# A change to a kernel

A Trainium2 kernel in Tile for eight cores. Each change is traced through the code before it is run; then its result is given, and at the end why.

## The inputs

From the reference program:

~~~python
kernel_name = 'mk_adaln_d1_jaxref_r8_7ec6e3'
~~~

The reference program's inputs, by name, type and shape, before any split over the cores:

~~~text
L0_attn_hidden_states: bfloat16 [4, 1024, 256]
L0_attn_W_qkv: bfloat16 [256, 8192]
L0_attn_W_z: bfloat16 [256, 4096]
L0_attn_W_b: bfloat16 [256, 32]
L0_attn_W_a: bfloat16 [256, 32]
L0_attn_conv_w: bfloat16 [8192, 4]
L0_attn_conv_b: bfloat16 [8192]
L0_attn_dt_bias: bfloat16 [32]
L0_attn_A_log: bfloat16 [32]
L0_attn_norm_gamma: bfloat16 [128]
L0_attn_W_out: bfloat16 [4096, 256]
L0_ffn_w_gate_up: bfloat16 [2048, 256]
L0_ffn_w_down: bfloat16 [256, 1024]
L0_c: bfloat16 [4, 256]
L0_wmod: bfloat16 [256, 1536]
~~~

## The kernel

This version passes the check below. Parts that the changes do not touch are left out, as marked.

~~~python
import concourse.bass as bass
from concourse import mybir
from concourse.kernels.custom_comms import collective
BF = mybir.dt.bfloat16
F32 = mybir.dt.float32
A = mybir.AluOpType
F = mybir.ActivationFunctionType
BIG = 30000.0
NH = 16
NC = 8
def input_shard_spec():
    b = ("core_a", "core_b")
    return {
        "L0_attn_hidden_states": (b, None, None),
        "L0_c": (b, None),
        "L0_attn_W_z": (None, "hbm"),
        "L0_attn_W_b": (None, "hbm"),
        "L0_attn_W_a": (None, "hbm"),
        "L0_attn_W_out": ("hbm", None),
        "L0_attn_dt_bias": ("hbm",),
        "L0_attn_A_log": ("hbm",),
    }
def kernel(tc, ins, outs):
    nc = tc.nc
    V, S, G, T, D = nc.vector, nc.scalar, nc.gpsimd, nc.tensor, nc.sync
    half = nc.sync.partition_id() % 2
    x_d, c_d = ins["L0_attn_hidden_states"], ins["L0_c"]
    wqkv, cw, cb = ins["L0_attn_W_qkv"], ins["L0_attn_conv_w"], ins["L0_attn_conv_b"]
    part_d = nc.dram_tensor("part_d", [1024, 256], BF)
    red_d = nc.dram_tensor("red_d", [512, 256], BF)
    fin_d = nc.dram_tensor("fin_d", [512, 256], BF)
    all_d = nc.dram_tensor("all_d", [4096, 256], BF)
    import contextlib
    with contextlib.ExitStack() as es:
        pool = lambda name, bufs=1, **k: es.enter_context(tc.tile_pool(name=name, bufs=bufs, **k))
        cp = pool("const")
        dr = pool("dr", 1, space=bass.MemoryType.DRAM)
        drp = pool("drp", 2, space=bass.MemoryType.DRAM)
        ps = pool("ps", 2, space=bass.MemoryType.PSUM)
        PSN = {"x": 3, "b": 2, "y": 2}
        def psum(tag, dt=F32, cols=512):
            return ps.tile([128, cols], dt, name=tag, tag=tag, bufs=PSN[tag])
        nwp = pool("nw")
        I32 = mybir.dt.int32
        def rsqrt(out, x, n):
            t = nwp.tile([128, 32], I32, name="nw_t", bufs=2)
            u = nwp.tile([128, 32], F32, name="nw_u", bufs=2)
            V.tensor_scalar(t[:, 0:n], x.bitcast(I32), 1, None, A.logical_shift_right)
            V.tensor_scalar(t[:, 0:n], t[:, 0:n], -1.0, 1597463007.0, A.mult, A.add)
            y = t[:, 0:n].bitcast(F32)
            for it in range(3):
                V.tensor_tensor(u[:, 0:n], y, y, A.mult)
                V.scalar_tensor_tensor(u[:, 0:n], u[:, 0:n], -0.5, x, A.mult, A.mult)
                V.scalar_tensor_tensor(out if it == 2 else y, u[:, 0:n], 1.5, y, A.add, A.mult)
        def weave(*items):
            live = [[g, float(n), 0, bg] for g, n, bg in [(i + (False,))[:3] for i in items]]
            while any(not l[3] for l in live):
                l = min(live, key=lambda l: (l[2] + 1) / l[1])
                try:
                    next(l[0])
                    l[2] += 1
                except StopIteration:
                    live.remove(l)
        def chain(*gens):
            for g in gens:
                yield from g
        ident = cp.tile([128, 128], BF, name="ident")
        ident_f = cp.tile([128, 128], F32, name="ident_f")
        upper = cp.tile([128, 128], BF, name="upper")
        ones_b = cp.tile([128, 128], BF, name="ones_b")
        cbv = cp.tile([128, 128], BF, name="cbv")
        onehot = lambda c: ident[:, c:c + 1].to_broadcast([128, 128])
        TT = [cp.tile([128, NH, 128], BF, name=f"TT{i}") for i in range(2)]
        WS = [cp.tile([128, NH, 128], BF, name=f"W{i}") for i in range(2)]
        mask16 = cp.tile([128, 4, 16], BF, name="mask16")
        Y0 = [cp.tile([128, 8, 4, 32], BF, name=f"Y0_{i}") for i in range(2)]
        Yd = [cp.tile([128, 576], BF, name=f"Yd_{i}") for i in range(2)]
        Y2d = cp.tile([128, 576], BF, name="Y2d")
        rnP = cp.tile([128, 128], F32, name="rnP")
        rstP = cp.tile([128, 128], F32, name="rstP")
        ssb = ps.tile([128, 512], F32, name="ssb", tag="ss", bufs=1)
        e_d = [dr.tile([128, NH, 128], BF, name=f"e_d{n}") for n in range(NC)]
        cT = cp.tile([128, 2], BF, name="cT")
        wqk = cp.tile([128, 2, 2048], BF, name="wqk")
        wv = cp.tile([128, 2, 2048], BF, name="wv")
        wz = cp.tile([128, 2, 2048], BF, name="wz")
        wout = cp.tile([128, NH, 256], BF, name="wout")
        cwf = cp.tile([128, 32, 4], F32, name="cwf")
        cbqf = cp.tile([128, 16], F32, name="cbqf")
        hT = cp.tile([128, 2, 1027], BF, name="hT")
        modc = cp.tile([128, 4, 2], F32, name="modc")
        gbB = cp.tile([128, 256], BF, name="gbB")
        tails = cp.tile([128, 32, 3], BF, name="tails")
        diag = cp.tile([128, 64, 128], BF, name="diag")
        diagv = cp.tile([128, 64, 128], BF, name="diagv")
        gamC = cp.tile([128, 128], F32, name="gamC")
        dj = cp.tile([128, 128], BF, name="dj")
        rows_d = dr.tile([128, 4, 2, 128], BF, name="rows_d")
        expg_d = dr.tile([128, 128], BF, name="expg_d")
        es2 = contextlib.ExitStack()
        stg = es2.enter_context(tc.tile_pool(name="stg", bufs=2))
        QK, VT, AT, PT, KT, RQ, D2, OG = {}, {}, {}, {}, {}, {}, {}, {}
        def proj_raw(w, t, t0, s):
            dst = stg.tile([128, 2, 259], BF, name="raw", bufs=4)
            pr = psum("y")
            for j in range(2):
                for k in range(2):
                    T.matmul(pr[:, 256 * j:256 * j + 256], lhsT=w[:, k, (t + j) * 128:(t + j) * 128 + 128],
                             rhs=hT[:, k, 3 + s * 256:3 + s * 256 + 256], start=(k == 0), stop=(k == 1))
            tl = tails[:, t0 + t:t0 + t + 2, :]
            G.tensor_copy(dst[:, :, 0:3], tl)
            S.copy(dst[:, :, 3:259], pr[:].rearrange("p (a b) -> p a b", a=2))
            if s < 3:
                G.tensor_copy(tl, dst[:, :, 256:259])
            return dst
        def proj_qk(s):
            qk = stg.tile([128, 16, 256], BF, name="qk", bufs=3)
            QK[s] = qk
            raws = {}
            def conv(t):
                pc = psum("y")
                for j in range(2):
                    for i in range(4):
                        T.matmul(pc[:, 256 * j:256 * j + 256], lhsT=diag[:, 4 * (t + j) + i, :], rhs=raws[t][:, j, 3 - i:259 - i], start=(i == 0), stop=(i == 3))
                for j in range(2):
                    S.activation(qk[:, t + j, :], pc[:, 256 * j:256 * j + 256], F.Silu, bias=cbqf[:, t + j:t + j + 1])
            def norm(t):
                sq = stg.tile([128, 2, 256], BF, name="sqk", bufs=1)
                V.tensor_tensor(sq[:], qk[:, t:t + 2, :], qk[:, t:t + 2, :], A.mult)
                for j in range(2):
                    for cc in range(2):
                        c0 = 64 + cc * 16 + t + j
                        T.matmul(ssb[:, c0:c0 + 1], lhsT=sq[:, j, cc * 128:cc * 128 + 128], rhs=ones_b[:, 0:1], start=True, stop=True)
            for t in range(0, 20, 2):
                if t < 16:
                    raws[t] = proj_raw(wqk, t, 0, s)
                    yield
                if s == 0 and t < 16:
                    for i in range(8):
                        V.tensor_scalar(diag[:, 4 * t + i, :], ident[:], cwf[:, t + i // 4, i % 4:i % 4 + 1], None, A.mult)
                if 2 <= t <= 16:
                    conv(t - 2)
                    yield
                if t >= 4:
                    norm(t - 4)
            yield
            rn0 = stg.tile([128, 2, 16], F32, name="rn0", bufs=1)
            rn1 = stg.tile([128, 2, 16], F32, name="rn1", bufs=1)
            rq = stg.tile([128, 2, 2, 8], F32, name="rq", bufs=3)
            RQ[s] = rq
            pn = ssb[:, 64:96].rearrange("p (a b) -> p a b", a=2)
            V.tensor_scalar(rn0[:, :, 0:8], pn[:, :, 0:8], 128.0, 128e-6, A.mult, A.add)
            V.tensor_scalar(rn0[:, :, 8:16], pn[:, :, 8:16], 1e-6, None, A.add)
            rsqrt(rn1[:].rearrange("p a b -> p (a b)"), rn0[:].rearrange("p a b -> p (a b)"), 32)
            V.tensor_copy(rq[:, 0, :, :], rn1[:, :, 0:8])
            V.tensor_tensor(rq[:, 1, :, :], rn1[:, :, 0:8], rn1[:, :, 0:8], A.mult)
            V.tensor_copy(rnP[:, 0:16].rearrange("p (a b) -> p a b", a=2), rn1[:, :, 8:16])
            yield
            prt = ssb[:, 128:256]
            T.transpose(prt, rnP[:], ident_f[:])
            rT = stg.tile([128, 128], BF, name="rT", bufs=1)
            V.tensor_copy(rT[:], prt)
            yield
            for cc in range(2):
                for t in range(0, 8, 4):
                    pb = psum("y")
                    for j in range(4):
                        T.matmul(pb[:, j * 128:j * 128 + 128], lhsT=onehot(cc * 8 + t + j), rhs=rT[:], start=True, stop=True)
                    kk = qk[:, 8 + t:12 + t, cc * 128:cc * 128 + 128]
                    V.tensor_tensor(kk, kk, pb[:].rearrange("p (a b) -> p a b", a=4), A.mult)
                    yield
        with tc.tile_pool(name="setup", bufs=1) as sp:
            cbq = sp.tile([128, 16], BF, name="cbq")
            ones_f = sp.tile([128, 128], F32, name="ones_f")
            upper_f = sp.tile([128, 128], F32, name="upper_f")
            mask_t = sp.tile([128, 64], F32, name="mask_t")
            mask_u = sp.tile([128, 64], F32, name="mask_u")
            mask_big = sp.tile([128, 128], BF, name="mask_big")
            wab = sp.tile([128, 2, 32], BF, name="wab")
            cwq = sp.tile([128, 32, 4], BF, name="cwq")
            gam = sp.tile([128, 1], BF, name="gam")
            gamf = sp.tile([128, 1], F32, name="gamf")
            dtb = sp.tile([128, NH], BF, name="dtb")
            alb = sp.tile([128, NH], BF, name="alb")
            wmod = sp.tile([128, 2, 1536], BF, name="wmod")
            xt = sp.tile([128, 8, 256], BF, name="xt")
            D.dma_start(out=cT[:], in_=c_d[0:1, :].rearrange("o (k p) -> p (o k)", p=128))
            S.dma_start(out=xt[:], in_=x_d[0, :, :].rearrange("(t p) d -> p t d", p=128))
            D.dma_start(out=wmod[:], in_=ins["L0_wmod"][:, :].rearrange("(k p) n -> p k n", p=128))
            for j in range(2):
                D.dma_start(out=wqk[:, :, 1024 * j:1024 * j + 1024],
                            in_=wqkv[:, bass.ds(half * 1024 + 2048 * j, 1024)].rearrange("(k p) n -> p k n", p=128))
                D.dma_start(out=cwq[:, 8 * j:8 * j + 8, :],
                            in_=cw[bass.ds(half * 1024 + 2048 * j, 1024), :].rearrange("(t p) k -> p t k", p=128))
                D.dma_start(out=cbq[:, 8 * j:8 * j + 8],
                            in_=cb[bass.ds(half * 1024 + 2048 * j, 1024)].rearrange("(t p) -> p t", p=128))
            S.dma_start(out=wab[:, :, 0:16], in_=ins["L0_attn_W_a"][:, :].rearrange("(k p) n -> p k n", p=128))
            S.dma_start(out=wab[:, :, 16:32], in_=ins["L0_attn_W_b"][:, :].rearrange("(k p) n -> p k n", p=128))
            S.dma_start(out=dtb[:], in_=ins["L0_attn_dt_bias"][:].unsqueeze(0).to_broadcast([128, NH]))
            S.dma_start(out=alb[:], in_=ins["L0_attn_A_log"][:].unsqueeze(0).to_broadcast([128, NH]))
            S.dma_start(out=gam[:], in_=ins["L0_attn_norm_gamma"][:].unsqueeze(1))
            D.dma_start(out=cwq[:, 16:32, :], in_=cw[bass.ds(half * 2048 + 4096, 2048), :].rearrange("(t p) k -> p t k", p=128))
            D.dma_start(out=wv[:], in_=wqkv[:, bass.ds(half * 2048 + 4096, 2048)].rearrange("(k p) n -> p k n", p=128))
            D.dma_start(out=wout[:], in_=ins["L0_attn_W_out"][:, :].rearrange("(h p) n -> p h n", p=128))
            D.dma_start(out=wz[:], in_=ins["L0_attn_W_z"][:, :].rearrange("(k p) n -> p k n", p=128))
            G.memset(ones_f[:], 1.0)
            G.affine_select(out=ident_f[:], in_=ones_f[:], pattern=[[-1, 128]], compare_op=A.is_equal, fill=0.0, base=0, channel_multiplier=1)
# ... lines 208 to 211 left out
            for t in (tails, rnP, rstP, *Y0, *Yd, Y2d):
                G.memset(t[:], 0.0)
            V.tensor_copy(ident[:], ident_f[:])
            V.tensor_copy(upper[:], upper_f[:])
            V.memset(ones_b[:], 1.0)
            V.memset(hT[:, :, 0:3], 0.0)
            V.memset(cbv[:], 0.0)
            D.dma_start(out=cbv[0:16, :], in_=cb[bass.ds(half * 2048 + 4096, 2048)].rearrange("(h c) -> h c", c=128))
            V.tensor_scalar(mask_big[:], upper[:], BIG, -BIG, A.mult, A.add)
            for el, er in (TT, WS):
                V.tensor_copy(el[:], ident[:].unsqueeze(1).to_broadcast([128, NH, 128]))
                V.tensor_copy(er[:], mask_big[:].unsqueeze(1).to_broadcast([128, NH, 128]))
            sc = sp.tile([128, 2], BF, name="sc")
            S.activation(sc[:], cT[:], F.Silu)
            scb = sp.tile([128, 2, 128], BF, name="scb")
            V.tensor_copy(scb[:], sc[:].unsqueeze(2).to_broadcast([128, 2, 128]))
            st = sp.tile([128, 8, 6], F32, name="st")
            mv = sp.tile([128, 8, 2], F32, name="mv")
            rs = sp.tile([128, 8], F32, name="rs")
            rs0 = sp.tile([128, 8], F32, name="rs0")
            for t in range(8):
                V.bn_stats(st[:, t, :], xt[:, t, :])
                V.bn_aggr(mv[:, t, :], st[:, t, :])
            V.tensor_scalar(rs0[:], mv[:, :, 1], 1e-5, None, A.add)
            rsqrt(rs[:], rs0[:], 8)
            pm = psum("x")
            for m, blk in enumerate((0, 1, 3, 4)):
                for k2 in range(2):
                    col = m * 2 + k2
                    for k in range(2):
                        T.matmul(pm[:, col:col + 1], lhsT=wmod[:, k, blk * 256 + k2 * 128: blk * 256 + k2 * 128 + 128], rhs=sc[:, k:k + 1],
                                 start=(k == 0), stop=(k == 1))
            V.tensor_copy(modc[:].rearrange("p a b -> p (a b)"), pm[:, 0:8])
            V.tensor_scalar(modc[:, 1, :], modc[:, 1, :], 1.0, None, A.add)
            V.tensor_scalar(modc[:, 3, :], modc[:, 3, :], 1.0, None, A.add)
            xn = sp.tile([128, 8, 256], BF, name="xn")
# ... lines 248 to 259 left out
            def gates():
# ... lines 261 to 265 left out
                ab = sp.tile([128, 8, 32], F32, name="ab")
# ... lines 267 to 269 left out
                eA = sp.tile([128, NH], F32, name="eA")
                yield
                S.activation(eA[:], alb[:], F.Exp)
                ax = sp.tile([128, 8, 32], F32, name="ax")
# ... lines 274 to 278 left out
                gg = sp.tile([128, 8, NH], F32, name="gg")
# ... lines 280 to 286 left out
                Gt = sp.tile([128, 128], F32, name="Gt")
                Ct = sp.tile([128, 128], F32, name="Ct")
                lb = sp.tile([128, 8, NH], F32, name="lb")
# ... lines 290 to 293 left out
                djf = sp.tile([128, 128], F32, name="djf")
# ... lines 295 to 300 left out
                rows = sp.tile([128, 4, 2, 128], BF, name="rows")
# ... lines 302 to 306 left out
                expg = sp.tile([128, 128], BF, name="expg")
# ... lines 308 to 315 left out
                g0 = sp.tile([128, 512], F32, name="g0")
                g1 = sp.tile([128, 512], F32, name="g1")
# ... lines 318 to 325 left out
                ga5 = sp.tile([128, 256], F32, name="ga5")
# ... lines 327 to 333 left out
        w1 = es2.enter_context(tc.tile_pool(name="w1", bufs=2))
        So = w1.tile([128, NH, 128], BF, name="Sst", bufs=1)
        def decay(ns):
            for n in ns:
# ... lines 338 to 340 left out
                et = stg.tile([128, NH, 128], BF, name="pP", bufs=4)
# ... lines 342 to 350 left out
        def proj_v(s):
            if s not in VT:
                VT[s] = [stg.tile([128, NH, 128], BF, name="vt", bufs=3) for _ in range(2)]
            vt = VT[s]
            rv = {}
            def conv(q, cc):
                pv = psum("y")
                for j in range(4):
                    r = rv[2 * q + j // 2]
                    T.matmul(pv[:, j * 128:j * 128 + 128], lhsT=onehot(4 * q + j), rhs=cbv[:], start=True, stop=False)
                    for i in range(4):
                        c0 = 3 + cc * 128 - i
                        T.matmul(pv[:, j * 128:j * 128 + 128], lhsT=r[:, j % 2, c0:c0 + 128], rhs=diagv[:, 16 * q + 4 * j + i, :],
                                 start=False, stop=(i == 3))
                S.activation(vt[cc][:, 4 * q:4 * q + 4, :].rearrange("p a b -> p (a b)"), pv[:], F.Silu)
            for q in range(5):
                for u in range(2):
                    if q < 4:
                        rv[2 * q + u] = proj_raw(wv, 4 * q + 2 * u, 16, s)
                        yield
                    if q > 0:
                        conv(q - 1, u)
                        yield
        def prep(s, cc):
            n = 2 * s + cc
            tk = slice(cc * 128, cc * 128 + 128)
            qk = QK[s]
            at = stg.tile([128, NH, 128], BF, name="at", bufs=2)
            pP = stg.tile([128, NH, 128], BF, name="pP", bufs=4)
            AT[n], PT[n] = at, pP
            ee = w1.tile([128, NH, 128], BF, name="ee", bufs=2)
            D.dma_start(out=ee[:], in_=e_d[n][:, :, :])
            for g in range(4):
                pk = psum("b")
                for w in range(2):
                    for j in range(2):
                        kh = 2 * g + j
                        T.matmul(pk[:, (2 * w + j) * 128:(2 * w + j) * 128 + 128], lhsT=qk[:, 8 + kh, tk], rhs=qk[:, 8 * (1 - w) + kh, tk], start=True, stop=True)
                kks = w1.tile([128, 2, 2, 128], BF, name="kks", bufs=2)
                S.copy(kks[:].rearrange("p a b c -> p (a b c)"), pk[:])
                e4 = ee[:, 4 * g:4 * g + 4, :].rearrange("p (a b) c -> p a b c", b=2)
                for w, dst in ((0, at), (1, pP)):
                    V.tensor_tensor(dst[:, 4 * g:4 * g + 4, :].rearrange("p (a b) c -> p a b c", b=2),
                                    kks[:, w, :, :].unsqueeze(2).to_broadcast([128, 2, 2, 128]), e4, A.mult)
                yield
        zt = stg.tile([128, NH, 128], BF, name="at", bufs=2)
        d2 = [[dr.tile([NH, 129, 128], BF, name=f"d2_{w}{cc}") for cc in range(2)] for w in range(2)]
# ... lines 398 to 401 left out
        def inv(s):
            d1 = [drp.tile([NH, 129, 128], BF, name=f"d1{cc}") for cc in range(2)]
            a32 = w1.tile([128, 32, 32], BF, name="a32", bufs=1)
            diag32 = [[4128, 64], [128, 32], [1, 32]]
            for cc in range(2):
                D.dma_start(out=d1[cc][:, 0:128, :].rearrange("h p c -> p h c"), in_=AT[2 * s + cc][:])
                v = d1[cc][:, :, :]
                D.dma_start(out=a32[64 * cc:64 * cc + 64, :, :], in_=bass.AP(v.tensor, v.offset, diag32))
            a16 = w1.tile([128, 2, 16, 16], BF, name="a16", bufs=1)
            t16 = w1.tile([128, 2, 16, 16], F32, name="t16", bufs=1)
            tmp = w1.tile([128, 2, 16, 16], BF, name="tmp16", bufs=1)
            G.memset(t16[:], 0.0)
            G.memset(t16[:].rearrange("p u a b -> p u (a b)")[:, :, ::17], 1.0)
            yield
            for u in range(2):
                us = slice(16 * u, 16 * u + 16)
                G.tensor_copy(a16[:, u, :, :], a32[:, us, us])
            G.memset(a32[:, 0:16, 16:32], 0.0)
            G.memset(a32[:, 16:32, 0:16], 0.0)
            yield
            for j in range(15):
                n = 15 - j
                G.tensor_tensor(tmp[:, :, :n, :j + 1], a16[:, :, j, j + 1:].unsqueeze(3).to_broadcast([128, 2, n, j + 1]),
                                t16[:, :, j:j + 1, :j + 1].to_broadcast([128, 2, n, j + 1]), A.mult)
                G.tensor_tensor(t16[:, :, j + 1:, :j + 1], t16[:, :, j + 1:, :j + 1], tmp[:, :, :n, :j + 1], A.subtract)
                yield
            for w in range(2):
                for u in range(2):
                    us = slice(16 * u, 16 * u + 16)
                    G.tensor_copy(a32[:, us, us], t16[:, u, :, :] if w == 0 else t16[:, u, :, :].rearrange("p a b -> p b a"))
                for cc in range(2):
                    v = d2[w][cc][:, :, :]
                    D.dma_start(out=bass.AP(v.tensor, v.offset, diag32), in_=a32[64 * cc:64 * cc + 64, :, :])
            yield
        def merge(s, cc):
            tt, at, W = TT[cc], AT[2 * s + cc], WS[cc]
            D.dma_start(out=W[:], in_=d2[0][cc][:, 0:128, :].rearrange("h p c -> p h c"))
            D.dma_start(out=tt[:], in_=d2[1][cc][:, 0:128, :].rearrange("h p c -> p h c"))
            yield
            MM = lambda out, lhsT, rhs: T.matmul(out, lhsT=lhsT, rhs=rhs, start=True, stop=True)
            for step in range(6):
                for g8 in range(2):
                    half_step(step, g8, tt, at, W, MM)
                    yield
        def half_step(step, g8, tt, at, W, MM):
            b = [slice(32 * r, 32 * r + 32) for r in range(4)]
            hs = slice(g8 * 8, g8 * 8 + 8)
# ... lines 449 to 493 left out
            elif step == 4:
# ... lines 495 to 498 left out
                V.tensor_copy(y2v[64:128, :, :], v4[64:128, :, :])
            else:
                p5 = psum("b")
                v5 = p5[:].rearrange("p (h c) -> p h c", h=8)
                for i, h in enumerate(hd):
                    MM(v5[:, i, :], y2[:, 64 * i:64 * i + 128], tt[:, h, 64:128])
                V.tensor_scalar(tt[0:64, hs, 64:128], v5[0:64, :, :], -1.0, None, A.mult)
        def seq(s, cc):
            n = 2 * s + cc
# ... lines 508 to 510 left out
            ktok = w1.tile([128, 8, 128], BF, name="ktok", bufs=1)
            if n < NC - 1:
                pt = psum("x", BF, 1024)
                for kh in range(8):
                    T.transpose(pt[:, kh * 128:kh * 128 + 128], qk[:, 8 + kh, tk], ident[:])
                V.tensor_copy(ktok[:].rearrange("p a b -> p (a b)"), pt[:])
            kgs, qgs, kds, rrs, uus, tzs = {}, {}, {}, {}, {}, {}
            def st0(q):
                kv = slice(2 * q, 2 * q + 2)
                if n < NC - 1:
                    kd = w1.tile([128, 4, 128], BF, name="kd", bufs=2)
                    kds[q] = kd
                    for h2 in range(2):
                        c0 = n * NH + 4 * q + h2
                        G.tensor_tensor(kd[:, h2:4:2, :], ktok[:, kv, :], dj[:, c0:c0 + 3:2].unsqueeze(2).to_broadcast([128, 2, 128]), A.mult)
                if n == 0:
                    return
                bb = w1.tile([128, 4, 128], BF, name="bb", bufs=3)
                D.dma_start(out=bb[:], in_=expg_d[n * NH + 4 * q:n * NH + 4 * q + 4, :].unsqueeze(0).to_broadcast([128, 4, 128]))
                b4 = bb[:].rearrange("p (a b) c -> p a b c", b=2)
                kg = kgs[q] = w1.tile([128, 4, 128], BF, name="kg", bufs=2)
                qg = qgs[q] = w1.tile([128, 4, 128], BF, name="qg", bufs=2)
                V.tensor_tensor(kg[:].rearrange("p (a b) c -> p a b c", b=2),
                                qk[:, 8 + 2 * q:10 + 2 * q, tk].unsqueeze(2).to_broadcast([128, 2, 2, 128]), b4, A.mult)
                V.tensor_tensor(qg[:].rearrange("p (a b) c -> p a b c", b=2),
                                qk[:, 2 * q:2 * q + 2, tk].unsqueeze(2).to_broadcast([128, 2, 2, 128]), b4, A.mult)
            def st1(q):
                if n == 0:
                    return
                p1 = psum("x")
                for j in range(4):
                    T.matmul(p1[:, j * 128:j * 128 + 128], lhsT=kgs[q][:, j, :], rhs=So[:, 4 * q + j, :], start=True, stop=True)
                rr = rrs[q] = w1.tile([128, 4, 128], BF, name="rr", bufs=2)
                V.tensor_tensor(rr[:], vt[:, 4 * q:4 * q + 4, :], p1[:].rearrange("p (a b) -> p a b", a=4), A.subtract)
            def stz(q):
                pz = psum("x")
                for j in range(4):
                    h = 4 * q + j
                    for k in range(2):
                        T.matmul(pz[:, j * 128:j * 128 + 128], lhsT=wz[:, k, h * 128:h * 128 + 128],
                                 rhs=hT[:, k, 3 + n * 128:3 + n * 128 + 128], start=(k == 0), stop=(k == 1))
                tz = tzs[q] = w1.tile([128, 4, 128], BF, name="tz", bufs=1)
                S.activation(tz[:].rearrange("p a b -> p (a b)"), pz[:], F.Tanh, scale=0.5)
            def st2(q):
                p2 = psum("x")
                for j in range(4):
                    T.matmul(p2[:, j * 128:j * 128 + 128], lhsT=tt[:, 4 * q + j, :],
                             rhs=rrs[q][:, j, :] if n > 0 else vt[:, 4 * q + j, :], start=True, stop=True)
                uu = uus[q] = w1.tile([128, 4, 128], BF, name="uu", bufs=2)
                S.copy(uu[:].rearrange("p a b -> p (a b)"), p2[:])
            def st3(q):
                hs = slice(4 * q, 4 * q + 4)
                uu = uus[q]
                p4 = psum("x")
                for j in range(4):
                    h = 4 * q + j
                    if n > 0:
                        T.matmul(p4[:, j * 128:j * 128 + 128], lhsT=So[:, h, :], rhs=qgs[q][:, j, :], start=True, stop=False)
                    T.matmul(p4[:, j * 128:j * 128 + 128], lhsT=uu[:, j, :], rhs=pP[:, h, :], start=(n == 0), stop=True)
                sq = w1.tile([128, 4, 128], BF, name="osq", bufs=1)
                S.activation(sq[:].rearrange("p a b -> p (a b)"), p4[:], F.Square)
                og = ogs[q] = w1.tile([128, 4, 128], BF, name="og", bufs=6)
                V.scalar_tensor_tensor(og[:].rearrange("p a b -> p (a b)"), tzs[q][:].rearrange("p a b -> p (a b)"), 1.0, p4[:], A.add, A.mult)
                if n < NC - 1:
                    p3 = psum("x")
                    for j in range(4):
                        T.matmul(p3[:, j * 128:j * 128 + 128], lhsT=kds[q][:, j, :], rhs=uu[:, j, :], start=True, stop=True)
                    if n > 0:
                        for j in range(4):
                            h = 4 * q + j
                            V.scalar_tensor_tensor(So[:, h, :], So[:, h, :], gamC[:, n * NH + h:n * NH + h + 1], p3[:, j * 128:j * 128 + 128], A.mult, A.add)
                    else:
                        V.tensor_copy(So[:, hs, :].rearrange("p a b -> p (a b)"), p3[:])
                return sq
            def st4(q, sq):
                for j in range(4):
                    c0 = (n % 2) * 16 + 4 * q + j
                    T.matmul(ssb[:, c0:c0 + 1], lhsT=sq[:, j, :], rhs=ones_b[:, 0:1], start=True, stop=True)
            st0(0)
            yield
            prev = None
            for q in range(4):
                if q < 3:
# ... lines 594 to 596 left out
                stz(q)
                if prev is not None:
                    st4(q - 1, prev)
                yield
                st2(q)
                yield
                prev = st3(q)
# ... lines 604 to 606 left out
        def fin(n):
            rq, og = RQ[n // 2], OG[n]
            cc = n % 2
            rst0 = w1.tile([128, 8, 2], F32, name="rst0", bufs=1)
            c0 = cc * 16
            V.tensor_tensor(rst0[:], ssb[:, c0:c0 + 16].rearrange("p (a b) -> p a b", b=2), rq[:, 1, cc, :].unsqueeze(2).to_broadcast([128, 8, 2]), A.mult)
            r2 = rst0[:].rearrange("p a b -> p (a b)")
            V.tensor_scalar(r2, r2, 1.0 / 128, 1e-6, A.mult, A.add)
            rst1 = w1.tile([128, 8, 2], F32, name="rst1", bufs=1)
            rsqrt(rst1[:].rearrange("p a b -> p (a b)"), r2, 16)
            V.tensor_tensor(rstP[:, 0:16].rearrange("p (a b) -> p a b", b=2), rst1[:], rq[:, 0, cc, :].unsqueeze(2).to_broadcast([128, 8, 2]), A.mult)
            yield
            prt = ssb[:, 128:256]
            T.transpose(prt, rstP[:], ident_f[:])
            rT = w1.tile([128, 128], BF, name="rT", bufs=1)
            V.tensor_copy(rT[:], prt)
            d3 = drp.tile([16, 128], BF, name="d3")
            D.dma_start(out=d3[:, :], in_=rT[0:16, :])
            for _ in range(4):
                yield
            for q in range(4):
                hs = slice(4 * q, 4 * q + 4)
                rb = w1.tile([128, 4, 128], BF, name="bb", bufs=3)
                D.dma_start(out=rb[:], in_=d3[4 * q:4 * q + 4, :].unsqueeze(0).to_broadcast([128, 4, 128]))
                V.tensor_tensor(og[q][:], og[q][:], rb[:], A.mult)
                yield
            po = ssb[:, 256:512]
            for h in range(NH):
                T.matmul(po, lhsT=og[h // 4][:, h % 4, :], rhs=wout[:, h, :], start=(h == 0), stop=(h == NH - 1))
            ob = w1.tile([128, 256], BF, name="ob", bufs=1)
            S.copy(ob[:], po)
            D.dma_start(out=part_d[n * 128:n * 128 + 128, :], in_=ob[:])
            yield
        HP = 1000
        def hp(g):
            while True:
                with tc.high_priority(offset=HP):
                    try:
                        next(g)
                    except StopIteration:
                        return
                yield
        MG = 13
        weave((decay((0, 1)), 8))
        weave((chain(prep(0, 0), prep(0, 1)), 1))
        weave((inv(0), 18), (decay(range(2, 8)), 24), (chain(proj_qk(1), proj_v(0)), 46))
        weave((hp(merge(0, 0)), MG), (hp(merge(0, 1)), MG))
        for s in range(4):
            if s < 3:
                C = chain(proj_qk(s + 2), proj_v(s + 1)) if s < 2 else proj_v(s + 1)
                nC = 46 if s < 2 else 20
                weave((seq(s, 0), 18), (hp(chain(prep(s + 1, 0), prep(s + 1, 1))), 8), (C, nC * 3, True))
                weave((seq(s, 1), 18), (hp(inv(s + 1)), 18), (fin(2 * s), 12), (C, nC * 3, True))
                weave((hp(merge(s + 1, 0)), MG), (hp(merge(s + 1, 1)), MG), (fin(2 * s + 1), 12), (C, nC * 0.4))
            else:
                weave((seq(s, 0), 18))
                weave((seq(s, 1), 18), (fin(2 * s), 12))
                weave((fin(7), 1))
        collective(tc, "ReduceScatter", A.add, [[0, 1], [2, 3], [4, 5], [6, 7]], [part_d[:, :]], [red_d[:, :]])
        es2.close()
        wgu = es.enter_context(tc.tile_pool(name="ffnp", bufs=1))
        x1 = wgu.tile([128, 4, 256], F32, name="x1")
        xh = wgu.tile([128, 4, 256], BF, name="xh")
        rd = wgu.tile([128, 4, 256], BF, name="rd")
        D.dma_start(out=xh[:], in_=x_d[0, bass.ds(half * 512, 512), :].rearrange("(t p) d -> p t d", p=128))
        D.dma_start(out=rd[:], in_=red_d[:, :].rearrange("(t p) d -> p t d", p=128))
        V.tensor_tensor(x1[:], xh[:], rd[:], A.add)
        h2T = wgu.tile([128, 2, 512], BF, name="h2T")
        st = wgu.tile([128, 4, 6], F32, name="st2")
        mv = wgu.tile([128, 4, 2], F32, name="mv2")
        rs = wgu.tile([128, 4], F32, name="rs2")
        rs0 = wgu.tile([128, 4], F32, name="rs02")
        for t in range(4):
            V.bn_stats(st[:, t, :], x1[:, t, :])
            V.bn_aggr(mv[:, t, :], st[:, t, :])
        V.tensor_scalar(rs0[:], mv[:, :, 1], 1e-5, None, A.add)
        rsqrt(rs[:], rs0[:], 4)
        for t in range(4):
            xn = wgu.tile([128, 256], BF, name="xn2")
            V.tensor_scalar(xn[:], x1[:, t, :], mv[:, t, 0:1], rs[:, t:t + 1], A.subtract, A.mult)
            pt = psum("x", BF, 1024)
            for k in range(2):
                T.transpose(pt[:, k * 128:k * 128 + 128], xn[:, k * 128:k * 128 + 128], ident[:])
            for k in range(2):
                V.tensor_scalar(h2T[:, k, t * 128:t * 128 + 128], pt[:, k * 128:k * 128 + 128],
                                modc[:, 3, k:k + 1], modc[:, 2, k:k + 1], A.mult, A.add)
        wdT = wgu.tile([128, 8, 256], BF, name="wdT")
        wd_n = wgu.tile([128, 2, 1024], BF, name="wd_n")
        D.dma_start(out=wd_n[:], in_=ins["L0_ffn_w_down"][:, :].rearrange("(k p) n -> p k n", p=128))
        for i in range(8):
            pt = psum("x", BF, 1024)
            for k in range(2):
                T.transpose(pt[:, k * 128:k * 128 + 128], wd_n[:, k, i * 128:i * 128 + 128], ident[:])
            V.tensor_tensor(wdT[:, i, :], pt[:, 0:256], gbB[:], A.mult)
        hh = wgu.tile([128, 8, 512], BF, name="hh")
        for i in range(8):
            wg = []
            for u in range(2):
                wn = wgu.tile([128, 256], BF, name=f"wn{u}", bufs=2)
                D.dma_start(out=wn[:], in_=ins["L0_ffn_w_gate_up"][u * 1024 + i * 128:u * 1024 + i * 128 + 128, :])
                pt = psum("x", BF, 1024)
                for k in range(2):
                    T.transpose(pt[:, k * 128:k * 128 + 128], wn[:, k * 128:k * 128 + 128], ident[:])
                wt = wgu.tile([128, 256], BF, name=f"wt{u}", bufs=2)
                V.tensor_copy(wt[:], pt[:, 0:256])
                pgu = psum("x")
                for k in range(2):
                    T.matmul(pgu[:], lhsT=wt[:, k * 128:k * 128 + 128], rhs=h2T[:, k, :], start=(k == 0), stop=(k == 1))
                wg.append(pgu)
            sg = wgu.tile([128, 512], BF, name="sg", bufs=2)
            S.activation(sg[:], wg[0][:], F.Silu)
            V.tensor_tensor(hh[:, i, :], sg[:], wg[1][:], A.mult)
        fo = wgu.tile([128, 4, 256], BF, name="fo")
        for t in range(4):
            pf = psum("y")
            for i in range(8):
                T.matmul(pf[:, 0:256], lhsT=hh[:, i, t * 128:t * 128 + 128], rhs=wdT[:, i, :], start=(i == 0), stop=(i == 7))
            V.tensor_tensor(fo[:, t, :], x1[:, t, :], pf[:, 0:256], A.add)
        D.dma_start(out=fin_d[:, :].rearrange("(t p) d -> p t d", p=128), in_=fo[:])
        collective(tc, "AllGather", A.bypass, [list(range(8))], [fin_d[:, :]], [all_d[:, :]])
        D.dma_start(out=outs[0][:, :, :].rearrange("b s d -> (b s) d"), in_=all_d[:, :])
~~~

## The check

Each version is built for the chip and then run in the instruction-level simulator with its race detector on. The run must end, and the outputs must be finite and agree with the reference within bounds. A version can fail by a data race, a semaphore race, a deadlock, NaN or inf, wrong values, a read of memory that it has not written, or a refusal by the build. The simulator fills memory that was never written with NaN and refuses most reads of bytes that still belong to an earlier tile. Tile gives a tile its slot at its first write; tiles of one tag take their slots in the order in which the code first writes them, while other ready work may be reordered; a deadlock over slots is found when the kernel is built. The race detector takes semaphore waits and drains, with what follows from them, as order. Queue order serves between TensorE's matmuls and transposes, except in the row-tile case below; on another engine it does not order a compute instruction's write after an earlier compute instruction's read, whatever the distance. It also counts as data races, when nothing orders them, two engines on one PSUM bank and 32-partition quadrant, reads included; two matmuls from different row tiles of one tiling mode into one bank and quadrant; and two Pool instructions in which different Q7 cores both read or both write the same 16 partitions, the cores being counted from each operand's start partition. A wait on an engine's compute instruction covers its earlier compute instructions. Most reads of SBUF or PSUM bytes last written under another tensor's name are refused, padding included.

## Change 1, to the kernel above

~~~diff
--- before.py
+++ after.py
@@ -1,6 +1,8 @@
 import concourse.bass as bass
 from concourse import mybir
-from concourse.kernels.custom_comms import collective
+from concourse.libnrt import PhysicalAddress
+from concourse.kernels.custom_comms.operand import DstId, remote_transfer
+from concourse.kernels.custom_comms.subchip_allgather import NODE, plan
 BF = mybir.dt.bfloat16
 F32 = mybir.dt.float32
 A = mybir.AluOpType
@@ -27,9 +29,6 @@
     x_d, c_d = ins["L0_attn_hidden_states"], ins["L0_c"]
     wqkv, cw, cb = ins["L0_attn_W_qkv"], ins["L0_attn_conv_w"], ins["L0_attn_conv_b"]
     part_d = nc.dram_tensor("part_d", [1024, 256], BF)
-    red_d = nc.dram_tensor("red_d", [512, 256], BF)
-    fin_d = nc.dram_tensor("fin_d", [512, 256], BF)
-    all_d = nc.dram_tensor("all_d", [4096, 256], BF)
     import contextlib
     with contextlib.ExitStack() as es:
         pool = lambda name, bufs=1, **k: es.enter_context(tc.tile_pool(name=name, bufs=bufs, **k))
@@ -52,6 +51,18 @@
                 V.tensor_tensor(u[:, 0:n], y, y, A.mult)
                 V.scalar_tensor_tensor(u[:, 0:n], u[:, 0:n], -0.5, x, A.mult, A.mult)
                 V.scalar_tensor_tensor(out if it == 2 else y, u[:, 0:n], 1.5, y, A.add, A.mult)
+        def weave(*items):
+            live = [[g, float(n), 0, bg] for g, n, bg in [(i + (False,))[:3] for i in items]]
+            while any(not l[3] for l in live):
+                l = min(live, key=lambda l: (l[2] + 1) / l[1])
+                try:
+                    next(l[0])
+                    l[2] += 1
+                except StopIteration:
+                    live.remove(l)
+        def chain(*gens):
+            for g in gens:
+                yield from g
         def weave(*items):
             live = [[g, float(n), 0, bg] for g, n, bg in [(i + (False,))[:3] for i in items]]
             while any(not l[3] for l in live):
@@ -97,7 +108,7 @@
         dj = cp.tile([128, 128], BF, name="dj")
         rows_d = dr.tile([128, 4, 2, 128], BF, name="rows_d")
         expg_d = dr.tile([128, 128], BF, name="expg_d")
-        es2 = contextlib.ExitStack()
+        es2 = es
         stg = es2.enter_context(tc.tile_pool(name="stg", bufs=2))
         QK, VT, AT, PT, KT, RQ, D2, OG = {}, {}, {}, {}, {}, {}, {}, {}
         def proj_raw(w, t, t0, s):
@@ -637,6 +648,102 @@
             S.copy(ob[:], po)
             D.dma_start(out=part_d[n * 128:n * 128 + 128, :], in_=ob[:])
             yield
+        view = lambda t, a, b: t[:, a:b, :].rearrange("p a b -> p (a b)")
+        wnat = view(diag, 0, 32).rearrange("p (t d) -> p t d", t=16)
+        wdn = view(diag, 32, 48).rearrange("p (k n) -> p k n", k=2)
+        wdT = view(diag, 48, 64).rearrange("p (i d) -> p i d", i=8)
+        x1 = view(diagv, 0, 16).bitcast(F32).rearrange("p (i d) -> p i d", i=4)
+        h2T = view(diagv, 16, 24).rearrange("p (k n) -> p k n", k=2)
+        xn2 = view(diagv, 24, 32).rearrange("p (i d) -> p i d", i=4)
+        xh = view(diagv, 32, 40).rearrange("p (i d) -> p i d", i=4)
+        own = view(diagv, 40, 48).rearrange("p (i d) -> p i d", i=4)
+        sgs = view(diagv, 48, 54).rearrange("p (i d) -> p i d", i=2)
+        hh = wv[:].rearrange("p a b -> p (a b)")
+        wguT = wqk
+        def ffn_weights():
+            D.dma_start(out=wnat, in_=ins["L0_ffn_w_gate_up"][:, :].rearrange("(t p) d -> p t d", p=128))
+            D.dma_start(out=wdn, in_=ins["L0_ffn_w_down"][:, :].rearrange("(k p) n -> p k n", p=128))
+            yield
+            for i in range(0, 16, 4):
+                pt = psum("y", BF, 1024)
+                for k in range(2):
+                    for j in range(4):
+                        T.transpose(pt[:, (4 * k + j) * 128:(4 * k + j) * 128 + 128], wnat[:, i + j, k * 128:k * 128 + 128], ident[:])
+                S.copy(wguT[:, :, i * 128:i * 128 + 512], pt[:].rearrange("p (k n) -> p k n", k=2))
+                yield
+            for i in range(0, 8, 4):
+                pt = psum("y", BF, 1024)
+                for j in range(4):
+                    for k in range(2):
+                        T.transpose(pt[:, (2 * j + k) * 128:(2 * j + k) * 128 + 128], wdn[:, k, (i + j) * 128:(i + j) * 128 + 128], ident[:])
+                V.tensor_tensor(wdT[:, i:i + 4, :], pt[:].rearrange("p (i d) -> p i d", i=4), gbB[:].unsqueeze(1).to_broadcast([128, 4, 256]), A.mult)
+                yield
+        chip = [list(range(8))]
+        same = plan(2, 0) == plan(2, 1)
+        def exchange(dst, src):
+            with tc.collective(replica_groups=chip, shared_outs=[dst], sems=2) as cc:
+                passed = cc.remote_sem_update_broadcast(cc.sems[1]).ins
+                for arm in tc.SwitchCoreId([mybir.EngineType.Pool], n=NODE if same else 4 * NODE):
+                    me = plan(2, arm.node_id_4 & 1)[arm.pa.phys]
+                    to = me.writes[1 - me.rank]
+                    pa = PhysicalAddress.from_phys(to.dst)
+                    cc.remote_dma_fused([remote_transfer(dst_ids=[DstId(rid=pa.rid, pnc=pa.pnc)], dma_engine_mask=to.engines,
+                                                         remote_sem=cc.sems[0].sem, src=src(me.rank), dst=dst)])
+                cc.wait_inc(cc.sems[0], 8, acquire=[dst])
+                cc.wait_inc(cc.sems[1], passed.remote_sem_inc(), acquire=[dst])
+        def ffn(i0, ni, recv):
+            N = 128 * ni
+            for i in range(i0, i0 + ni):
+                D.dma_start(out=own[:, i, :], in_=part_d[bass.ds(half * 128 + i * 256, 128), :])
+            st = w1.tile([128, 3, 6], F32, name="st2", bufs=1)
+            mv = w1.tile([128, 3, 2], F32, name="mv2", bufs=1)
+            rs = w1.tile([128, 3], F32, name="rs2", bufs=1)
+            rs0 = w1.tile([128, 3], F32, name="rs02", bufs=1)
+            for i in range(ni):
+                V.tensor_tensor(x1[:, i0 + i, :], xh[:, i0 + i, :], own[:, i0 + i, :], A.add)
+                V.tensor_tensor(x1[:, i0 + i, :], x1[:, i0 + i, :], recv[:, i, :], A.add)
+                V.bn_stats(st[:, i, :], x1[:, i0 + i, :])
+                V.bn_aggr(mv[:, i, :], st[:, i, :])
+            yield
+            V.tensor_scalar(rs0[:, 0:ni], mv[:, 0:ni, 1], 1e-5, None, A.add)
+            rsqrt(rs[:, 0:ni], rs0[:, 0:ni], ni)
+            for i in range(ni):
+                V.tensor_scalar(xn2[:, i0 + i, :], x1[:, i0 + i, :], mv[:, i, 0:1], rs[:, i:i + 1], A.subtract, A.mult)
+            yield
+            for k in range(2):
+                pt = psum("b", BF, 1024)
+                for i in range(ni):
+                    T.transpose(pt[:, i * 128:i * 128 + 128], xn2[:, i0 + i, k * 128:k * 128 + 128], ident[:])
+                V.tensor_scalar(h2T[:, k, i0 * 128:i0 * 128 + N], pt[:, 0:N], modc[:, 3, k:k + 1], modc[:, 2, k:k + 1], A.mult, A.add)
+            yield
+            hv = hh[:, i0 * 1024:i0 * 1024 + 8 * N].rearrange("p (i n) -> p i n", i=8)
+            step = 2 if ni == 1 else 1
+            for i in range(0, 8, step):
+                pgu = [psum("y"), psum("y")]
+                for u in range(2):
+                    for j in range(step):
+                        c0 = u * 1024 + (i + j) * 128
+                        for k in range(2):
+                            T.matmul(pgu[u][:, j * N:j * N + N], lhsT=wguT[:, k, c0:c0 + 128], rhs=h2T[:, k, i0 * 128:i0 * 128 + N], start=(k == 0), stop=(k == 1))
+                sg = sgs[:, (i // step) % 2, 0:step * N]
+                S.activation(sg, pgu[0][:, 0:step * N], F.Silu)
+                V.tensor_tensor(hv[:, i:i + step, :].rearrange("p a b -> p (a b)"), sg, pgu[1][:, 0:step * N], A.mult)
+                yield
+            for i in range(ni):
+                pf = psum("b")
+                for j in range(8):
+                    T.matmul(pf[:, 0:256], lhsT=hv[:, j, i * 128:i * 128 + 128], rhs=wdT[:, j, :], start=(j == 0), stop=(j == 7))
+                V.tensor_tensor(xn2[:, i0 + i, :], x1[:, i0 + i, :], pf[:, 0:256], A.add)
+                yield
+        def gather(dst, src, i0, ni):
+            with tc.collective(replica_groups=chip, shared_outs=[dst], sems=1) as cc:
+                inc = cc.remote_dma_broadcast_einops(dst, src, remote_sem=cc.sems[0], repeat="R p f -> S p R f")
+                cc.wait_inc(cc.sems[0], inc, acquire=[dst])
+            for r in range(8):
+                o = outs[0][r // 2, :, :].rearrange("(i h p) d -> h p i d", h=2, p=128)[r % 2, :, i0:i0 + ni, :]
+                (D if r % 2 else S).dma_start(out=o, in_=dst[:, r, :].rearrange("p (i d) -> p i d", i=ni))
+        R1 = view(diagv, 54, 60).rearrange("p (i d) -> p i d", i=3)
+        R2 = view(diagv, 60, 62).rearrange("p (i d) -> p i d", i=1)
         HP = 1000
         def hp(g):
             while True:
@@ -653,75 +760,23 @@
         weave((hp(merge(0, 0)), MG), (hp(merge(0, 1)), MG))
         for s in range(4):
             if s < 3:
-                C = chain(proj_qk(s + 2), proj_v(s + 1)) if s < 2 else proj_v(s + 1)
-                nC = 46 if s < 2 else 20
+                C = chain(proj_qk(s + 2), proj_v(s + 1)) if s < 2 else chain(proj_v(s + 1), ffn_weights())
+                nC = 46 if s < 2 else 27
                 weave((seq(s, 0), 18), (hp(chain(prep(s + 1, 0), prep(s + 1, 1))), 8), (C, nC * 3, True))
                 weave((seq(s, 1), 18), (hp(inv(s + 1)), 18), (fin(2 * s), 12), (C, nC * 3, True))
                 weave((hp(merge(s + 1, 0)), MG), (hp(merge(s + 1, 1)), MG), (fin(2 * s + 1), 12), (C, nC * 0.4))
             else:
-                weave((seq(s, 0), 18))
-                weave((seq(s, 1), 18), (fin(2 * s), 12))
+                for i in range(4):
+                    D.dma_start(out=xh[:, i, :], in_=x_d[0, bass.ds(half * 128 + i * 256, 128), :])
+                pv = part_d[:, :].rearrange("(i h p) d -> h p i d", h=2, p=128)
+                exchange(R1, lambda rank: pv[1 - rank, :, 0:3, :])
+                f1 = ffn(0, 3, R1)
+                weave((seq(s, 0), 18), (f1, 30, True))
+                weave((seq(s, 1), 18), (fin(2 * s), 12), (f1, 18))
                 weave((fin(7), 1))
-        collective(tc, "ReduceScatter", A.add, [[0, 1], [2, 3], [4, 5], [6, 7]], [part_d[:, :]], [red_d[:, :]])
-        es2.close()
-        wgu = es.enter_context(tc.tile_pool(name="ffnp", bufs=1))
-        x1 = wgu.tile([128, 4, 256], F32, name="x1")
-        xh = wgu.tile([128, 4, 256], BF, name="xh")
-        rd = wgu.tile([128, 4, 256], BF, name="rd")
-        D.dma_start(out=xh[:], in_=x_d[0, bass.ds(half * 512, 512), :].rearrange("(t p) d -> p t d", p=128))
-        D.dma_start(out=rd[:], in_=red_d[:, :].rearrange("(t p) d -> p t d", p=128))
-        V.tensor_tensor(x1[:], xh[:], rd[:], A.add)
-        h2T = wgu.tile([128, 2, 512], BF, name="h2T")
-        st = wgu.tile([128, 4, 6], F32, name="st2")
-        mv = wgu.tile([128, 4, 2], F32, name="mv2")
-        rs = wgu.tile([128, 4], F32, name="rs2")
-        rs0 = wgu.tile([128, 4], F32, name="rs02")
-        for t in range(4):
-            V.bn_stats(st[:, t, :], x1[:, t, :])
-            V.bn_aggr(mv[:, t, :], st[:, t, :])
-        V.tensor_scalar(rs0[:], mv[:, :, 1], 1e-5, None, A.add)
-        rsqrt(rs[:], rs0[:], 4)
-        for t in range(4):
-            xn = wgu.tile([128, 256], BF, name="xn2")
-            V.tensor_scalar(xn[:], x1[:, t, :], mv[:, t, 0:1], rs[:, t:t + 1], A.subtract, A.mult)
-            pt = psum("x", BF, 1024)
-            for k in range(2):
-                T.transpose(pt[:, k * 128:k * 128 + 128], xn[:, k * 128:k * 128 + 128], ident[:])
-            for k in range(2):
-                V.tensor_scalar(h2T[:, k, t * 128:t * 128 + 128], pt[:, k * 128:k * 128 + 128],
-                                modc[:, 3, k:k + 1], modc[:, 2, k:k + 1], A.mult, A.add)
-        wdT = wgu.tile([128, 8, 256], BF, name="wdT")
-        wd_n = wgu.tile([128, 2, 1024], BF, name="wd_n")
-        D.dma_start(out=wd_n[:], in_=ins["L0_ffn_w_down"][:, :].rearrange("(k p) n -> p k n", p=128))
-        for i in range(8):
-            pt = psum("x", BF, 1024)
-            for k in range(2):
-                T.transpose(pt[:, k * 128:k * 128 + 128], wd_n[:, k, i * 128:i * 128 + 128], ident[:])
-            V.tensor_tensor(wdT[:, i, :], pt[:, 0:256], gbB[:], A.mult)
-        hh = wgu.tile([128, 8, 512], BF, name="hh")
-        for i in range(8):
-            wg = []
-            for u in range(2):
-                wn = wgu.tile([128, 256], BF, name=f"wn{u}", bufs=2)
-                D.dma_start(out=wn[:], in_=ins["L0_ffn_w_gate_up"][u * 1024 + i * 128:u * 1024 + i * 128 + 128, :])
-                pt = psum("x", BF, 1024)
-                for k in range(2):
-                    T.transpose(pt[:, k * 128:k * 128 + 128], wn[:, k * 128:k * 128 + 128], ident[:])
-                wt = wgu.tile([128, 256], BF, name=f"wt{u}", bufs=2)
-                V.tensor_copy(wt[:], pt[:, 0:256])
-                pgu = psum("x")
-                for k in range(2):
-                    T.matmul(pgu[:], lhsT=wt[:, k * 128:k * 128 + 128], rhs=h2T[:, k, :], start=(k == 0), stop=(k == 1))
-                wg.append(pgu)
-            sg = wgu.tile([128, 512], BF, name="sg", bufs=2)
-            S.activation(sg[:], wg[0][:], F.Silu)
-            V.tensor_tensor(hh[:, i, :], sg[:], wg[1][:], A.mult)
-        fo = wgu.tile([128, 4, 256], BF, name="fo")
-        for t in range(4):
-            pf = psum("y")
-            for i in range(8):
-                T.matmul(pf[:, 0:256], lhsT=hh[:, i, t * 128:t * 128 + 128], rhs=wdT[:, i, :], start=(i == 0), stop=(i == 7))
-            V.tensor_tensor(fo[:, t, :], x1[:, t, :], pf[:, 0:256], A.add)
-        D.dma_start(out=fin_d[:, :].rearrange("(t p) d -> p t d", p=128), in_=fo[:])
-        collective(tc, "AllGather", A.bypass, [list(range(8))], [fin_d[:, :]], [all_d[:, :]])
-        D.dma_start(out=outs[0][:, :, :].rearrange("b s d -> (b s) d"), in_=all_d[:, :])
+                exchange(R2, lambda rank: pv[1 - rank, :, 3:4, :])
+                g1 = view(diag, 0, 48).rearrange("p (r f) -> p r f", r=8)
+                gather(g1, view(diagv, 24, 30), 0, 3)
+                weave((ffn(3, 1, R2), 1))
+                g2 = wz[:, 0, :].rearrange("p (r f) -> p r f", r=8)
+                gather(g2, view(diagv, 30, 32), 3, 1)
~~~

### Trace

1. The hunks, in order.
   - Imports: `collective` goes; `PhysicalAddress`, `DstId`, `remote_transfer`, `NODE` and `plan` come.
   - `red_d`, `fin_d`, `all_d` go; `part_d` stays.
   - A second `weave` and `chain`, textually equal, are added.
   - `es2 = es`, so `stg` and `w1` stay open to the end.
   - New views lie over `diag`, `diagv`, `wv`, `wqk`. New are `ffn_weights` (tag "y"), `exchange` (two semaphores), `ffn` (tags "b", "y"; four small `w1` tiles), `gather` (one semaphore), `R1`, `R2`.
   - The schedule gains `ffn_weights` at s = 2 and exchange, ffn and gather at s = 3. The old tail goes.

2. View sizes, in blocks of 128 bf16.
   - `diag`: `wnat` 0-32 is 4096 = 16*256. `wdn` 32-48 is 2048 = 2*1024. `wdT` 48-64 is 2048 = 8*256.
   - `diagv`: `x1` 0-16 is 2048 bf16, which is 1024 fp32 = 4*256. `h2T` 16-24, `xn2` 24-32, `xh` 32-40 and `own` 40-48 hold 1024 each. `sgs` 48-54 is 768 = 2*384. `R1` 54-60 is 768, `R2` 60-62 is 256.
   - No two overlap, and all keep their tile's own name.
   - `hh` over `wv` has 4096: `i0 = 0` takes 0 to 3072, `i0 = 3` takes 3072 to 4096.

3. Are the old contents dead when overwritten? `diag` and `wqk` serve `proj_qk`, last called for 3 in the C of s = 1. That C ends in a weave with `(C, nC * 0.4)`, which has no True flag, so it runs dry before s = 2. `diagv` and `wv` serve `proj_v(3)`, which precedes `ffn_weights` in the chain and is also exhausted in the last weave of s = 2. `xh` is loaded only at s = 3. Tile tracks read-then-write on the same tiles, so these reuses are ordered.

4. `ffn_weights`: at `i = 0, 4, 8, 12` eight transposes fill a [128, 1024] bf16 tile, one 2 KiB bank. Column `(4 * k + j) * 128` holds half k of row block i + j, and the copy to `wguT[:, :, i*128 : i*128+512]` ends at 2048. `ffn` reads `c0 = u * 1024 + (i + j) * 128`, gate for u = 0 and up for u = 1, as the removed code did. For `wdT`, column `(2 * j + k) * 128` matches `"p (i d)"` with d = 256. Values agree.

5. `ffn(0, 3, R1)`: N = 384, step = 1. Each `pgu` is 384 fp32, 1536 bytes, in one bank. Two "y" tiles are live against two slots, and no yield divides their allocation from their readers. The next trip waits for `S.activation` and `V.tensor_tensor`, neither of which needs a later "y" tile. `ffn(3, 1, R2)`: N = 128, step = 2, so 256 columns; the j = 0 group closes before j = 1 opens. The Trainium skill's PSUM page says that a first matmul clears bits, not data, so the finished group stays intact.

6. Tag "b" holds bf16 [128, 1024] and fp32 [128, 512], both one bank. At s = 3 no `prep` or `merge` runs. PSUM remains 3 + 2 + 2 + 1 = 8 banks.

7. SBUF space. `es2 = es` removes the release, but "ffnp" is gone as well. Printed totals per partition: `cp` 98,400; `nw` 512; `stg` 67,584; `w1` before the change 44,928. The sum is 211,424 bytes. New `w1` tiles are 72, 24, 12 and 12 bytes, which pad to 96 + 32 + 32 + 32 = 192. That makes 211,616 against 208 KiB = 212,992, so 1,376 bytes remain. Left-out lines may hold further tiles; the old kernel fits with at most 1,568 bytes of such, and the growth is small.

8. Row mapping. `pv` splits `part_d` as (i, h, p). `exchange` sends `pv[1 - rank, :, 0:3, :]`, the chunks that the peer owns, and the receiver adds `own` rows at `half * 128 + i * 256`. `xh` uses the same rows. The output writes `[r % 2, :, i0:i0 + ni, :]` of batch `r // 2`. This is the interleaved split throughout, provided that `me.rank` equals the parity of the core; `plan` is not printed.

9. Are `part_d` rows written before they are sent? Chunks 0 to 5 come from `fin(0)` to `fin(5)`; `fin(5)` is consumed in the last weave of s = 2, before `exchange(R1)`. Chunks 6 and 7 come from `fin(6)` and `fin(7)`, both before `exchange(R2)`. The loads of `own` run when `f1` is first stepped, after the same writes.

10. Can the peer write R1 while `proj_v(3)` here still reads `diagv`? `shared_outs=[dst]` declares the destination to the collective, whose ready signals its peers wait for. Reads then follow `acquire=[dst]` on both waits. That closes the destination side at both ends.

11. Semaphores. `sems[0]` is waited on for 8, the increment of one transfer with `to.engines`; the mask's width is not printed. `sems[1]` counts broadcasts from all cores through `passed.remote_sem_inc()`, so no core leaves until all eight have entered. A pairwise transfer alone would not give that, and the second wait supplies it. `gather` receives from all eight and gets it from its data.

12. Cross-core cycle? Pool waits in `exchange`, and Vector's `f1` additions wait for it. The senders need only chunks up to 5, whose producers precede the call on every core. All cores issue R1, R2, g1, g2 in one order. No cycle shows.

13. `gather(g1, …)`: `g1` is `diag` blocks 0-48, 6144 = 8*768, over `wnat` and `wdn`, whose transposes are done; `wdT` is outside. Its source is `xn2` rows 0-2. `ffn(3, 1)` writes row 3, blocks 30-32, and reads `wdT`, so neither meets the transfer. `g2` is `wz[:, 0, :]`, 2048 = 8*256. The last `wz` reads are those of `stz(3)` in `seq(3, 1)`, before `fin(7)`.

14. Legality: Pool gets no PSUM operand and DMA none. Vector's additions take one PSUM input at most, and bf16 PSUM is only read by Scalar and Vector. `seq` is partly left out, but its weave entry is unchanged except for the company of `f1` and, at s = 2, of `ffn_weights` in C. In the first weave `f1` (14 yields, weight 30) runs dry or is carried on to the second, where it is not background.

15. Weighing: sizes, lifetimes, space and rows all agree. The riskiest access is the peer's write into R1 over `diagv`, closed by `shared_outs=[dst]` with the two acquiring waits. What remains open is the unprinted behaviour of `plan`, the count of 8 and the fused remote transfer, where a semaphore fault would be the likeliest miss. The forecast is a pass.

Verdict before the run: it passes the check (chance of passing: 71 in 100).

### Result

The version passed the check.

## Why change 1 passed

A near version was refused by the build:

~~~text
ValueError: Not enough space for pool "w1" with 45.5625 kb per partition, max_allocated=0 in MemoryType.SB. There was 43.25 kb per partition left
Pool allocated at kernel.py:385
~~~

From that version to this one:

~~~diff
--- before.py
+++ after.py
@@ -730,13 +730,10 @@
                 V.tensor_tensor(hv[:, i:i + step, :].rearrange("p a b -> p (a b)"), sg, pgu[1][:, 0:step * N], A.mult)
                 yield
-            fo = w1.tile([128, 3, 256], BF, name="fo", bufs=1)
-            FO[i0] = fo
             for i in range(ni):
                 pf = psum("b")
                 for j in range(8):
                     T.matmul(pf[:, 0:256], lhsT=hv[:, j, i * 128:i * 128 + 128], rhs=wdT[:, j, :], start=(j == 0), stop=(j == 7))
-                V.tensor_tensor(fo[:, i, :], x1[:, i0 + i, :], pf[:, 0:256], A.add)
-                yield
-        FO = {}
+                V.tensor_tensor(xn2[:, i0 + i, :], x1[:, i0 + i, :], pf[:, 0:256], A.add)
+                yield
         def gather(dst, src, i0, ni):
             with tc.collective(replica_groups=chip, shared_outs=[dst], sems=1) as cc:
@@ -746,6 +743,6 @@
                 o = outs[0][r // 2, :, :].rearrange("(i h p) d -> h p i d", h=2, p=128)[r % 2, :, i0:i0 + ni, :]
                 (D if r % 2 else S).dma_start(out=o, in_=dst[:, r, :].rearrange("p (i d) -> p i d", i=ni))
-        R1 = stg.tile([128, 3, 256], BF, name="R1", bufs=1)
-        R2 = stg.tile([128, 1, 256], BF, name="R2", bufs=1)
+        R1 = view(diagv, 54, 60).rearrange("p (i d) -> p i d", i=3)
+        R2 = view(diagv, 60, 62).rearrange("p (i d) -> p i d", i=1)
         HP = 1000
         def hp(g):
@@ -773,13 +770,13 @@
                     D.dma_start(out=xh[:, i, :], in_=x_d[0, bass.ds(half * 128 + i * 256, 128), :])
                 pv = part_d[:, :].rearrange("(i h p) d -> h p i d", h=2, p=128)
-                exchange(R1[:], lambda rank: pv[1 - rank, :, 0:3, :])
+                exchange(R1, lambda rank: pv[1 - rank, :, 0:3, :])
                 f1 = ffn(0, 3, R1)
                 weave((seq(s, 0), 18), (f1, 30, True))
                 weave((seq(s, 1), 18), (fin(2 * s), 12), (f1, 18))
                 weave((fin(7), 1))
-                exchange(R2[:], lambda rank: pv[1 - rank, :, 3:4, :])
+                exchange(R2, lambda rank: pv[1 - rank, :, 3:4, :])
                 g1 = view(diag, 0, 48).rearrange("p (r f) -> p r f", r=8)
-                gather(g1, FO[0][:].rearrange("p a b -> p (a b)"), 0, 3)
+                gather(g1, view(diagv, 24, 30), 0, 3)
                 weave((ffn(3, 1, R2), 1))
                 g2 = wz[:, 0, :].rearrange("p (r f) -> p r f", r=8)
-                gather(g2, FO[3][:, 0, :], 3, 1)
+                gather(g2, view(diagv, 30, 32), 3, 1)
~~~

SBUF space is where this could most easily have broken, since the exchange and the FFN now run while `stg` and `w1` are still open, so their buffers must fit beside both pools.

The message decides it: the near version's `w1` needed 45.5625 KiB (46,656 bytes) with 43.25 KiB (44,288 bytes) left, 2,368 short. Two differences account for it. `fo = w1.tile([128, 3, 256], BF, name="fo", bufs=1)` costs 1,536 bytes in `w1`. `R1 = stg.tile(...)` and `R2 = stg.tile(...)` cost 1,536 + 512 = 2,048 in `stg`, opened earlier.

The passing version writes the result into `xn2` and lays `R1` and `R2` over `diagv`. Then `w1` needs 45,120 bytes with 46,336 left: 1,216 spare. Either move alone would still fall short by arithmetic (not run): 832 bytes without `fo` only, 320 with the views only.

The reuse is sound by the code. `proj_v(3)`, the last reader of `diagv` as convolution weights, precedes `ffn_weights` in one chain, which the last weave of s = 2 runs dry. `xn2` is already read by the transposes before `V.tensor_tensor(xn2[:, i0 + i, :], ...)` overwrites it. `shared_outs=[dst]` declares the reused destination to the collective, and `acquire=[dst]` makes later reads wait.

On a chip. No chip run of this version is shown, and a pass in the simulator leaves that open.

The trace in hindsight. The forecast was right. Step 7 decided it: its 45,120 bytes for `w1` equals the message's 46,656 less `fo`'s 1,536.

False: step 7, "so 1,376 bytes remain"; the message gives 46,336 − 45,120 = 1,216, so 160 bytes lie outside its printed sum. Step 11, "no core leaves until all eight have entered", with its like for `gather` ("gets it from its data"), and step 12, "Pool waits in `exchange`", as far as it means these waits: `wait_inc` executes nothing by default and holds no engine; this core's later accesses to `dst` wait.

Under the simulator the pass settles the doubts of steps 8, 11 and 15 on `plan`, the count 8 and the fused transfer. Step 7's small-growth allowance and step 14 on `seq` rested partly on left-out lines.

To carry over. When a change keeps pools open to the end and adds buffers, sum every open pool's tiles in padded bytes against the limit. For each new buffer laid over an old tile, find the old tile's last reader.
